# Cross-attention followed by a grouped top-k mixture-of-experts layer

A Trainium2 kernel in raw Bass, and a series of changes to it. Each change is traced through the code, then its result is given.

PE projects normalised inputs and context to queries and keys. ACT and DVE split each result into three bf16 parts, a high, a middle and a low one, and SP sends these through `qk_dram` into `stack`. For 32 pairs of a batch and two heads, PE forms the scores once for DVE's `row_max`, running `AHEAD` pairs in front, and once transposed with the negated maxima added, which ACT passes through `Exp` for the product with `vs`. Pool prepares mask biases, issues the later weight loads and forms the low parts of the expert weights; later steps route tokens to experts and accumulate their outputs. PSUM banks such as `t_ps`, `o_ps` and `m_ps` are used in turn by several steps. Only explicit semaphore waits, and each engine's own program order, keep the five engines apart.

## The inputs

The reference program's inputs, by name, type and shape:

~~~text
x: float32 [4, 256, 128]
ctx_1024: float32 [4, 256, 128]
mask_BxSxS2_ik0: int32 [4, 256, 256]
L0_xattn_w_q: float32 [128, 128]
L0_xattn_w_k: float32 [128, 128]
L0_xattn_w_v: float32 [128, 128]
L0_xattn_w_o: float32 [128, 128]
L0_xattn_b_o: float32 [128]
L0_ffn_gate_w: float32 [32, 128]
L0_ffn_gate_bias: float32 [32]
L0_ffn_expert_gate: float32 [32, 64, 128]
L0_ffn_expert_up: float32 [32, 64, 128]
L0_ffn_expert_down: float32 [32, 128, 64]
L0_ffn_shared_gate: float32 [128, 128]
L0_ffn_shared_up: float32 [128, 128]
L0_ffn_shared_down: float32 [128, 128]
~~~

## The kernel

This version passes the check below. Parts that the changes do not touch are left out, as marked.

~~~python
from contextlib import ExitStack
import numpy as np
import concourse.bass as bass
from concourse import mybir
F32 = mybir.dt.float32
F32R = mybir.dt.float32r
BF16 = mybir.dt.bfloat16
I32 = mybir.dt.int32
ALU = mybir.AluOpType
ACT = mybir.ActivationFunctionType
AX = mybir.AxisListType
P = 128
B, S, D = 4, 256, 128
H, DK = 16, 8
T = B * S
NC = T // P
QC = S // P
PAIRS = H // 2
PARTS = 3
BLOCKS = 6
STACK = BLOCKS * DK
STACKM = STACK + PARTS
HALFP = P // 2
VW = 32
VSLOT = VW // 2
E, I = 32, 64
NG, GE = 4, 8
TOPK = 8
FF = E * I + 2 * I
NI = FF // P
HALF = T // 2
HC = HALF // P
MASKED = -float(2**30)
QSCALE = float(1.0 / np.sqrt(np.float32(DK)))
EPS = 1e-5
ROUTED_SCALING = 2.5
FILL = -3.0e38
TAKEN = 3.0e38
PART_RING = 4
LAG = 2
PIECES = 4
AHEAD = 12
KSPANS = [(0, S), (S, S), (2 * S, 2 * S)]
QSPANS = [(b * S, S) for b in range(B)]
def build(nc, x, ctxT, wqT, wkT, wvT, woT, bo, maskq, maskT, gwT, gbias, wgT, wuT, wdT,
          ident, identb, sel, ones, qk_dram, m_dram, outT):
    with ExitStack() as ctx:
        def sb(name, shape, dt):
            return ctx.enter_context(nc.sbuf_tensor(name, shape, dt))
        def sb_twice(first, then):
            with ExitStack() as early:
                before = [early.enter_context(nc.sbuf_tensor(*t)) for t in first]
            return before, [sb(*t) for t in then]
        def psum(name, shape, dt=F32):
            return ctx.enter_context(nc.psum_tensor(name, shape, dt))
        def sem(name):
            return ctx.enter_context(nc.semaphore(name))
# ... lines 58 to 79 left out
        def vs_of(u):
            return vs[:, :, :, :].rearrange("p c (g u j) w -> p (c g) u j w", u=2, j=4)[:, :, u]
# ... lines 82 to 166 left out
        v_ps = sem("v_ps")
        v_ready = sem("v_ready")
        dve_step = sem("dve_step")
        s_ready = sem("s_ready")
# ... lines 171 to 207 left out
                uses += [("ntop", b + 1)]
            uses += [("o", b, 0)]
            if b >= 1:
                uses += [("xn2T", b - 1), ("logit", b - 1)]
        uses += [("wT", 0), ("o", B - 1, 1), ("on", B - 1), ("proj", B - 1), ("xn2T", B - 1), ("logit", B - 1),
                 ("eneg", 1), ("wT", 1)]
        def use(*key):
            return uses.index(tuple(key))
        pair_col = [(b, p) for b in range(B) for p in range(PAIRS)]
        NP = len(pair_col)
        def span_of(b):
            return min(b, len(KSPANS) - 1)
        def k_place(i):
            return t_ps[:, 0, 0:KSPANS[i][1]]
        def q_place(b):
            return t_ps[:, 0 if b == B - 1 else 1, 0:S]
        block = ctx.enter_context(nc.Block())
        @block.sync
        def _(sp):
            xv = x.rearrange("(c p) d -> p c d", p=P)
            sp.dma_start(x_sb[:, 0:QC, :], xv[:, 0:QC, :]).then_inc(d_x, 16)
            sp.dma_start(mq_sb[:, 0, :, :], maskq[0].rearrange("(c p) k -> p c k", p=P)).then_inc(d_mq[0], 16)
            sp.dma_start(wk_sb[:, :], wkT).then_inc(d_wk, 16)
            sp.dma_start(ctxT_sb[:, 0:S], ctxT[:, 0:S]).then_inc(d_ctx, 16)
            sp.dma_start(id_sb[:, :], ident).then_inc(d_id, 16)
            sp.dma_start(wq_sb[:, :], wqT).then_inc(d_wq, 16)
            sp.dma_start(x_sb[:, QC:NC, :], xv[:, QC:NC, :]).then_inc(d_xrest, 16)
            def to_dram(which, parts, span, part, count, block, times, out):
                t0, n = span
                src = parts[:, part:part + count, t0:t0 + n]
                if times > 1:
                    src = src.broadcast_to([P, times, n])
                sp.dma_start(qk_dram[block:block + count * times, :, which, t0:t0 + n].rearrange("c r t -> r c t"),
                             src).then_inc(out, 16)
            def k_to_dram(i):
                sp.wait_ge(k_low, i + 1)
                for block, count in ((0, 3), (3, 2), (5, 1)):
                    to_dram(1, kp, KSPANS[i], 0, count, block, 1, k_out[i])
            def q_to_dram(i):
                sp.wait_ge(q_high, 2 * i + 1)
                to_dram(0, qp, QSPANS[i], 0, 1, 0, 3, q_out[i])
                sp.wait_ge(q_high, 2 * i + 2)
                to_dram(0, qp, QSPANS[i], 1, 1, 3, 2, q_out[i])
                sp.wait_ge(q_low, i + 1)
                to_dram(0, qp, QSPANS[i], 2, 1, 5, 1, q_out[i])
            def stacks_back(b):
                t0, n = QSPANS[b]
                sp.wait_ge(k_out[span_of(b)], 48)
                sp.wait_ge(q_out[b], 48)
                src = qk_dram.rearrange("c (d j p) w t -> j (c d) (p w) t", d=DK, j=2)
                for j in range(2):
                    sp.dma_start(stack[HALFP * j:HALFP * j + STACK, :, :, t0:t0 + n].rearrange("r p w t -> r (p w) t"),
                                 src[j, :, :, t0:t0 + n]).then_inc(stack_in[b], 16)
            sp.dma_start(wv_sb[:, :], wvT).then_inc(d_wv, 16)
            sp.dma_start(idb_sb[:, :], identb).then_inc(d_idb, 16)
            k_to_dram(0)
            sp.dma_start(ctxT_sb[:, S:T], ctxT[:, S:T]).then_inc(d_ctxrest, 16)
            sp.dma_start(mq_sb[:, 1, :, :], maskq[1].rearrange("(c p) k -> p c k", p=P)).then_inc(d_mq[1], 16)
            q_to_dram(0)
            stacks_back(0)
            k_to_dram(1)
            q_to_dram(1)
            stacks_back(1)
            for b in range(B):
                sp.wait_ge(ntopT_ready, b + 1)
                sp.dma_start(m_dram[b], ntopT[:, b % 2, :]).then_inc(m_out[b], 16)
                sp.wait_ge(m_out[b], 16)
                src = m_dram[b].rearrange("(c p j) t -> j c p t", c=PARTS, j=2)
                for j in range(2):
                    sp.dma_start(stack[HALFP * j + STACK:HALFP * j + STACKM, :, 0, b * S:(b + 1) * S],
                                 src[j]).then_inc(m_in[b], 16)
                if b == 0:
                    k_to_dram(2)
                    for late in range(2, B):
                        q_to_dram(late)
                        stacks_back(late)
            for f in range(2):
                sp.wait_ge(yT_ready, f + 1)
                sp.dma_start(outT[:, f * HALF:(f + 1) * HALF], yT[:, f * HALF:(f + 1) * HALF]).then_inc(stored, 16)
            sp.wait_ge(stored, 32)
        @block.gpsimd
        def _(pool):
            nc.gpsimd.memset(minus_half[:, :], -0.5).then_inc(pool_set, 1)
            pool.wait_ge(pool_set, 1)
            for n, (a, e) in enumerate(((0, QC), (QC, NC))):
                pool.wait_ge(var_ready, n + 1)
                nc.gpsimd.tensor_tensor(rstd[:, a:e], vareps[:, a:e], minus_half[:, a:e], ALU.pow).then_inc(rstd_ready, 1)
            for u in range(2):
                v, ones_at = vs_of(u), u * VSLOT + DK
                if u:
                    nc.gpsimd.memset(v[:, :, :, 0:VSLOT], 0.0)
                nc.gpsimd.memset(v[:, :, :, ones_at:ones_at + 1], 1.0)
                nc.gpsimd.memset(v[:, :, :, ones_at + 1:VW], 0.0)
            nc.gpsimd.memset(gscore[:, :, NG:10], FILL)
            nc.gpsimd.memset(gtake[:, :, 2:8], FILL).then_inc(pool_set, 1)
            pool.wait_ge(biasq_ready, 2)
            for b in range(2, B):
                pool.wait_ge(d_mq[b], 16)
                nc.gpsimd.tensor_scalar(biasq[:, b, :, :], mq_sb[:, b, :, :], 0.0, MASKED,
                                        ALU.is_equal, ALU.mult).then_inc(biasq_ready, 1)
            pool.dma_start(w_sb[:, :], wgT).then_inc(d_wg, 16)
            for b in range(B):
                pool.wait_ge(d_mt[b], 16)
                nc.gpsimd.tensor_scalar(biast[:, b, :, :], mt_sb[:, b, :, :], 0.0, MASKED,
                                        ALU.is_equal, ALU.mult).then_inc(biast_ready, 1)
            pool.dma_start(bo_sb[:, :], bo.partition_broadcast(P)).then_inc(d_bo, 16)
            pool.dma_start(wo_sb[:, :], woT).then_inc(d_wo, 16)
            pool.dma_start(gw_sb[:, :], gwT).then_inc(d_gw, 16)
            pool.dma_start(gb_sb[:, :], gbias.partition_broadcast(P)).then_inc(d_gb, 16)
            pool.wait_ge(d_bo, 16)
            pool.wait_ge(xn_ready, NC)
            for c in range(NC):
                last = nc.gpsimd.tensor_tensor(xb_sb[:, c, :], x_sb[:, c, :], bo_sb[:, :], ALU.add)
            last.then_inc(bo_added, 1)
            pool.wait_ge(d_gw, 16)
            nc.gpsimd.tensor_copy(gwh[:, :], gw_sb[:, :]).then_inc(gw_split, 1)
            pool.wait_ge(gw_split, 1)
            nc.gpsimd.tensor_tensor(gwl[:, :], gw_sb[:, :], gwh[:, :].bitcast(F32), ALU.subtract).then_inc(gw_split, 1)
            def rstd2_step(b):
                pool.wait_ge(var2_ready, b + 1)
                cs = slice(QC * b, QC * b + QC)
                nc.gpsimd.tensor_tensor(rstd2[:, cs], vareps2[:, cs], minus_half[:, cs], ALU.pow).then_inc(rstd2_ready, 1)
            for r, (hi, lo) in enumerate(((wgh, wgl), (wuh, wul))):
                pool.wait_ge(w_rounded, PIECES * (r + 1))
                nc.gpsimd.tensor_tensor(lo[:, :], w_sb[:, :], hi[:, :].bitcast(F32), ALU.subtract).then_inc(w_split, 1)
                if r == 0:
                    pool.wait_ge(m_in[1], 32)
                    pool.wait_ge(w_split, 1)
                    pool.dma_start(w_sb[:, :], wuT).then_inc(d_wu, 16)
                    pool.wait_ge(biasq_ready, B)
                    pool.wait_ge(biast_ready, B)
                    pool.dma_start(wd_sb[:, :, :], wdT.rearrange("(c p) d -> p c d", p=P)).then_inc(d_wd, 16)
                    pool.dma_start(sel_sb, sel).then_inc(d_sel, 16)
                    rstd2_step(0)
            rstd2_step(1)
            pool.wait_ge(wd_split, PIECES)
            nc.gpsimd.tensor_tensor(wdl[:, :, :], wd_sb[:, :, :], wdh[:, :, :].bitcast(F32),
                                    ALU.subtract).then_inc(wd_split, 1)
            rstd2_step(2)
            for k in range(2 * NI):
                if k == 5:
                    rstd2_step(3)
                pool.wait_ge(hidh_ready, k + 1)
                nc.gpsimd.tensor_tensor(hidl[:, k % PART_RING, :], hid[:, k % 3, :],
                                        hidh[:, k % PART_RING, :].bitcast(F32), ALU.subtract).then_inc(hidl_ready, 1)
        @block.tensor
        def _(pe):
            def m_use(*key):
                n = use(*key)
                if n:
                    pe.wait_ge(m_read, n)
            def k_proj(i):
                t0, n = KSPANS[i]
                if i:
                    pe.wait_ge(d_ctxrest, 16)
                    pe.wait_ge(k_rest, i)
                nc.tensor.matmul(k_place(i), wk_sb[:, :], ctxT_sb[:, t0:t0 + n],
                                 start=True, stop=True).then_inc(k_ps, 1)
            def x_transposes(i):
                t0, n = QSPANS[i]
                m_use("xnT", i)
                pe.wait_ge(xn_ready, (t0 + n) // P)
                for c in range(n // P):
                    last = nc.tensor.transpose(m_ps[:, c * P:(c + 1) * P], xn[:, t0 // P + c, :], id_sb[:, :])
                last.then_inc(m_written, 1)
            def q_proj(i):
                t0, n = QSPANS[i]
                pe.wait_ge(xnT_ready, i + 1)
                if i == B - 1:
                    pe.wait_ge(k_rest, len(KSPANS))
                elif i:
                    pe.wait_ge(q_rest, i)
                nc.tensor.matmul(q_place(i), wq_sb[:, :], xnT[:, t0:t0 + n],
                                 start=True, stop=True).then_inc(q_ps, 1)
            def keep_warm(count):
                pe.wait_ge(v_ready, 4)
                for _ in range(count):
                    nc.tensor.matmul(o_ps[:, :], idb_sb[:, :], biasq[:, 0, :, :], start=True, stop=True)
            def v_proj(i):
                pe.wait_ge(v_ready if i else d_wv, 2 * i if i else 16)
                for c in range(4):
                    last = nc.tensor.matmul(o_ps[:, c * P:(c + 1) * P],
                                            ctxT_sb[:, (4 * i + c) * P:(4 * i + c + 1) * P], wv_sb[:, :],
                                            start=True, stop=True)
                last.then_inc(v_ps, 1)
            def scores(n):
                b, p = pair_col[n]
                t0 = b * S
                r = 2 * (n % 2)
                if n >= 2:
                    pe.wait_ge(top_ready, n - 1)
                if p == 0:
                    pe.wait_ge(biasq_ready, b + 1)
                    pe.wait_ge(stack_in[b], 32)
                for j in range(2):
                    nc.tensor.matmul(s_ps[:, r + j, :], idb_sb[:, :], biasq[:, b, :, :],
                                     start=True, stop=False, skip_group_check=True)
                for c in range(QC):
                    for j in range(2):
                        rows = slice(HALFP * j, HALFP * j + STACK)
                        last = nc.tensor.matmul(s_ps[:, r + j, c * S:(c + 1) * S],
                                                stack[rows, p, 0, t0 + c * P:t0 + (c + 1) * P],
                                                stack[rows, p, 1, t0:t0 + S],
                                                start=False, stop=True, skip_group_check=True)
                last.then_inc(s_ready, 1)
            def scores_t(n):
                b, p = pair_col[n]
                t0 = b * S
                if n == 0:
                    pe.wait_ge(k_rest, len(KSPANS))
                    pe.wait_ge(q_rest, B)
                    pe.wait_ge(d_ones, 32)
                if p == 0:
                    pe.wait_ge(biast_ready, b + 1)
                    pe.wait_ge(m_in[b], 32)
                for j in range(2):
                    if n >= 1:
                        pe.wait_ge(p_ready, 2 * n - 1 + j)
                    nc.tensor.matmul(t_ps[:, j, :], idb_sb[:, :], biast[:, b, :, :],
                                     start=True, stop=False, skip_group_check=True)
                    rows = slice(HALFP * j, HALFP * j + STACKM)
                    for c in range(QC):
                        last = nc.tensor.matmul(t_ps[:, j, c * S:(c + 1) * S],
                                                stack[rows, p, 1, t0 + c * P:t0 + (c + 1) * P],
                                                stack[rows, p, 0, t0:t0 + S],
                                                start=False, stop=True, skip_group_check=True)
                    last.then_inc(t_ready, 1)
            def pv(q):
                b, g, u = q // 4, q // 2 % 2, q % 2
                pe.wait_ge(p_ready, 4 * q + 4)
                if q == 0:
                    pe.wait_ge(v_ready, 4)
                    pe.wait_ge(pool_set, 2)
                if b >= 1 and u == 0:
# ... lines 442 to 451 left out
            def ntop_transpose(b):
                m_use("ntop", b)
                pe.wait_ge(ntop_ready, b + 1)
                for c in range(QC):
                    last = nc.tensor.transpose(m_psb[0:PARTS * H, c * P:(c + 1) * P], ntop[:, c, :, :], idb_sb[:, :])
                last.then_inc(m_written, 1)
            def o_transpose(b, half):
                m_use("o", b, half)
                pe.wait_ge(oT_ready, 2 * b + half + 1)
                for c in range(QC):
                    last = nc.tensor.transpose(m_ps[:, c * P:(c + 1) * P], oT[:, half, c * P:(c + 1) * P], id_sb[:, :])
                last.then_inc(m_written, 1)
            def on_transpose(b):
                m_use("on", b)
                pe.wait_ge(o_ready, 2 * b + 2)
                for c in range(QC):
                    last = nc.tensor.transpose(m_ps[:, c * P:(c + 1) * P], o_sb[:, QC * b + c, :], id_sb[:, :])
                last.then_inc(m_written, 1)
# ... lines 470 to 478 left out
            def xn2_transpose(b):
                m_use("xn2T", b)
                pe.wait_ge(xn2_ready, b + 1)
                for c in range(QC):
                    last = nc.tensor.transpose(m_ps[:, c * P:(c + 1) * P], xn2[:, QC * b + c, :], id_sb[:, :])
                last.then_inc(m_written, 1)
            def logits(b):
# ... lines 486 to 492 left out
                nc.tensor.matmul(out, gwh[:, :], xl[:, t], start=False, stop=False)
                nc.tensor.matmul(out, gwl[:, :], xh[:, t], start=False, stop=True).then_inc(m_written, 1)
            def eneg_transpose(f):
                m_use("eneg", f)
# ... lines 497 to 508 left out
            def y_bank(f):
                return o_ps if f == 0 else m_ps
            def residual(f):
# ... lines 512 to 517 left out
                for c in range(HC):
                    nc.tensor.matmul(y_bank(f)[:, c * P:(c + 1) * P], x1[:, HC * f + c, :], id_sb[:, :],
                                     start=(c == 0), stop=False, skip_group_check=True)
            def gate_up(k):
                f, i = divmod(k, NI)
# ... lines 523 to 526 left out
                if k == 0:
                    pe.wait_ge(top_ready, NP)
                    pe.wait_ge(p_ready, 2 * NP)
                    pe.wait_ge(w_split, 2)
                    pe.wait_ge(d_sel, 16)
                for r, (hi, lo, ready, free) in enumerate(((wgh, wgl, g_ready, gate_ready),
                                                           (wuh, wul, u_ready, gu_ready))):
                    if k >= 2:
                        pe.wait_ge(free, k - 1)
                    out = s_ps[:, 2 * r + k % 2, :]
                    nc.tensor.matmul(out, hi[:, w], xh[:, t], start=True, stop=False)
                    nc.tensor.matmul(out, hi[:, w], xl[:, t], start=False, stop=False)
                    nc.tensor.matmul(out, lo[:, w], xh[:, t], start=False, stop=True).then_inc(ready, 1)
                if i < NI - 1:
                    if i == 0:
                        pe.wait_ge(wT_ready, f + 1)
                    if k >= 2:
                        pe.wait_ge(hid_ready, k - 1)
                    nc.tensor.matmul(t_ps[:, k % 2, :], sel_sb[:, w], wT[:, t],
                                     start=True, stop=True).then_inc(wb_ready, 1)
            def down(k):
                f, i = divmod(k, NI)
                pe.wait_ge(hidh_ready, k + 1)
                if k == 0:
                    pe.wait_ge(wd_split, PIECES + 1)
                out, h, l = y_bank(f)[:, :], hidh[:, k % PART_RING, :], hidl[:, k % PART_RING, :]
                nc.tensor.matmul(out, wdh[:, i, :], h, start=False, stop=False, skip_group_check=True)
                nc.tensor.matmul(out, wdl[:, i, :], h, start=False, stop=False, skip_group_check=True)
                pe.wait_ge(hidl_ready, k + 1)
                nc.tensor.matmul(out, wdh[:, i, :], l, start=False, stop=(i == NI - 1),
                                 skip_group_check=True).then_inc(down_done, 1)
            pe.wait_ge(d_wk, 16)
            pe.wait_ge(d_ctx, 16)
            k_proj(0)
            pe.wait_ge(d_id, 16)
            x_transposes(0)
            pe.wait_ge(d_wq, 16)
            q_proj(0)
            k_proj(1)
            v_proj(0)
            x_transposes(1)
            k_proj(2)
            q_proj(1)
            pe.wait_ge(d_idb, 16)
            for n in range(AHEAD):
                scores(n)
                if n == PAIRS + 1:
                    ntop_transpose(0)
                    v_proj(1)
                    x_transposes(2)
                    q_proj(2)
                if n == PAIRS + 2:
                    keep_warm(12)
                    x_transposes(3)
                    keep_warm(4)
                    q_proj(3)
            for n in range(NP):
                b, p = pair_col[n]
                if n >= 1 and n + AHEAD < NP:
                    scores(n + AHEAD)
                scores_t(n)
                if n == 0:
                    scores(AHEAD)
                if n >= 2 and n % 2 == 0:
                    pv(n // 2 - 1)
                if (b, p) == (B - 1, 0):
                    eneg_transpose(0)
                if b >= 1 and p == 1:
                    o_transpose(b - 1, 1)
                if b >= 1 and p == 2:
# ... lines 597 to 621 left out
        def _(act):
            def high_part(i, ps, place, span, parts, high, scale):
                t0, n = span
                act.wait_ge(ps, i + 1)
                nc.scalar.activation(parts[:, 0, t0:t0 + n], place, ACT.Copy, scale=scale).then_inc(high, 1)
            def mid_part(i, span, parts, high, rest_ready, rest):
                t0, n = span
                act.wait_ge(rest_ready, i + 1)
                nc.scalar.activation(parts[:, 1, t0:t0 + n], rest[:, 0:n], ACT.Copy).then_inc(high, 1)
            def v_copy(i):
                act.wait_ge(v_ps, i + 1)
                for u in range(2):
                    src = o_ps[:, :].rearrange("p (c u j d) -> p c u j d", u=2, j=4, d=DK)[:, :, u]
                    nc.scalar.activation(vs_of(u)[:, 8 * i:8 * i + 8, :, u * VSLOT:u * VSLOT + DK], src,
                                         ACT.Copy).then_inc(v_ready, 1)
            def xnT_copy(i):
                t0, n = QSPANS[i]
                act.wait_ge(m_written, use("xnT", i) + 1)
                nc.scalar.activation(xnT[:, t0:t0 + n], m_ps[:, 0:n], ACT.Copy).then_inc(m_read, 1)
                act.wait_ge(m_read, use("xnT", i) + 1)
                act.sem_inc(xnT_ready, 1)
            def ntopT_copy(b):
                act.wait_ge(m_written, use("ntop", b) + 1)
                if b >= 2:
                    act.wait_ge(m_out[b - 2], 16)
                nc.scalar.activation(ntopT[:, b % 2, :], m_psb[0:PARTS * H, 0:S], ACT.Copy).then_inc(m_read, 1)
                act.wait_ge(m_read, use("ntop", b) + 1)
                act.sem_inc(ntopT_ready, 1)
            def exp(n):
                if n >= 4:
                    act.wait_ge(pv_done, (n - 4) // 2 + 1)
                for j in range(2):
                    act.wait_ge(t_ready, 2 * n + j + 1)
                    nc.scalar.activation(prob[:, n % 4, j, :, :].rearrange("p c q -> p (c q)"), t_ps[:, j, :],
                                         ACT.Exp).then_inc(p_ready, 1)
            def oT_copy(h):
                act.wait_ge(pv_done, 2 * h + 2)
                if h >= 2:
                    act.wait_ge(m_written, use("o", h // 2 - 1, h % 2) + 1)
                nc.scalar.activation(oT[:, h % 2, :], o_ps[:, h % 2 * S:(h % 2 + 1) * S], ACT.Copy).then_inc(oT_ready, 1)
            def onT_copy(b):
                act.wait_ge(m_written, use("on", b) + 1)
                nc.scalar.activation(onT[:, :], m_ps[:, 0:S], ACT.Copy).then_inc(m_read, 1)
                act.wait_ge(m_read, use("on", b) + 1)
                act.sem_inc(onT_ready, 1)
            def xh_copy(b):
                act.wait_ge(m_written, use("xn2T", b) + 1)
                nc.scalar.activation(xh[:, b * S:(b + 1) * S], m_ps[:, 0:S], ACT.Copy).then_inc(xh_ready, 1)
            def eneg_step(b):
                act.wait_ge(m_written, use("logit", b) + 1)
                nc.scalar.activation(eneg[0:E, b * S:(b + 1) * S], m_ps[0:E, 0:S], ACT.Exp, scale=-1.0).then_inc(m_read, 1)
                act.wait_ge(m_read, use("logit", b) + 1)
                act.sem_inc(eneg_ready, 1)
            def wT_copy(f):
                act.wait_ge(m_written, use("wT", f) + 1)
                nc.scalar.activation(wT[:, f * HALF:(f + 1) * HALF], m_psb[0:PARTS * E, 0:HALF], ACT.Copy).then_inc(m_read, 1)
                act.wait_ge(m_read, use("wT", f) + 1)
                act.sem_inc(wT_ready, 1)
            def w_high(r, i):
                if i == 0:
                    act.wait_ge((d_wg, d_wu)[r], 16)
                c = slice(i * FF // PIECES, (i + 1) * FF // PIECES)
                nc.scalar.activation((wgh, wuh)[r][:, c], w_sb[:, c], ACT.Copy).then_inc(w_rounded, 1)
            def silu(k):
                act.wait_ge(g_ready, k + 1)
                if k >= 3:
                    act.wait_ge(gu_ready, k - 2)
                nc.scalar.activation(gate[:, k % 3, :], s_ps[:, k % 2, :], ACT.Silu).then_inc(gate_ready, 1)
            def hidden_high(k):
                act.wait_ge(hid_ready, k + 1)
                if k >= PART_RING:
                    act.wait_ge(down_done, k - PART_RING + 1)
                nc.scalar.activation(hidh[:, k % PART_RING, :], hid[:, k % 3, :], ACT.Copy).then_inc(hidh_ready, 1)
            def wd_high(i):
                if i == 0:
                    for out in q_out + k_out:
                        act.wait_ge(out, 48)
                    act.wait_ge(v_ps, 2)
                    act.wait_ge(d_wd, 16)
                c = slice(i * FF // PIECES, (i + 1) * FF // PIECES)
                nc.scalar.activation(wdh[:, :, :].rearrange("p c d -> p (c d)")[:, c],
                                     wd_sb[:, :, :].rearrange("p c d -> p (c d)")[:, c], ACT.Copy).then_inc(wd_split, 1)
            def y_copy(f):
                act.wait_ge(down_done, (f + 1) * NI)
                bank = o_ps if f == 0 else m_ps
                nc.scalar.activation(yT[:, f * HALF:(f + 1) * HALF], bank[:, :], ACT.Copy).then_inc(yT_ready, 1)
            def k_high_part(i):
                high_part(i, k_ps, k_place(i), KSPANS[i], kp, k_high, 1.0)
            def k_mid_part(i):
                mid_part(i, KSPANS[i], kp, k_high, k_rest, rest_k)
            def q_high_part(i):
                high_part(i, q_ps, q_place(i), QSPANS[i], qp, q_high, QSCALE)
            def q_mid_part(i):
                mid_part(i, QSPANS[i], qp, q_high, q_rest, rest_q[:, i % 2, :])
            for i in range(2):
                k_high_part(i)
                k_mid_part(i)
                xnT_copy(i)
                q_high_part(i)
                q_mid_part(i)
            v_copy(0)
            k_high_part(2)
            act.wait_ge(stack_in[0], 32)
            for b in range(2, B):
                act.dma_start(mq_sb[:, b, :, :], maskq[b].rearrange("(c p) k -> p c k", p=P)).then_inc(d_mq[b], 16)
            for b in range(B):
                act.dma_start(mt_sb[:, b, :, :], maskT[b].rearrange("(c p) k -> p c k", p=P)).then_inc(d_mt[b], 16)
            for j in range(2):
                act.dma_start(stack[HALFP * j + STACK:HALFP * j + STACKM, :, 1, :],
                              ones.rearrange("c (p t) -> c p t", p=PAIRS)).then_inc(d_ones, 16)
            ntopT_copy(0)
            v_copy(1)
            xnT_copy(2)
            k_mid_part(2)
            q_high_part(2)
            q_mid_part(2)
            xnT_copy(3)
            q_high_part(3)
            q_mid_part(3)
            for n in range(NP):
                b, p = pair_col[n]
                exp(n)
                if n >= 4 and n % 4 == 0:
                    oT_copy(n // 4 - 1)
                if 2 <= n < 2 + PIECES:
                    w_high(0, n - 2)
                if 12 <= n < 12 + PIECES:
                    w_high(1, n - 12)
                if 16 <= n < 16 + PIECES:
                    wd_high(n - 16)
                if b >= 1 and p == 2:
                    onT_copy(b - 1)
                if p == 4 and b + 1 < B:
                    ntopT_copy(b + 1)
                if b >= 1 and p == 6:
                    xh_copy(b - 1)
                if b >= 1 and p == 7:
                    eneg_step(b - 1)
            wT_copy(0)
            oT_copy(NP // 4 - 1)
            steps = {2: lambda: onT_copy(B - 1), 6: lambda: xh_copy(B - 1), 7: lambda: eneg_step(B - 1),
                     NI - 1: lambda: wT_copy(1)}
            steps[NI + LAG] = lambda: y_copy(0)
            for k in range(2 * NI + 1):
                if k < 2 * NI:
# ... lines 767 to 773 left out
        def _(dve):
            chain = [0]
            def link(ins):
                chain[0] += 1
                ins.then_inc(dve_step, 1)
                dve.wait_ge(dve_step, chain[0])
            def bias_q(b):
                dve.wait_ge(d_mq[b], 16)
                link(nc.vector.tensor_scalar(biasq[:, b, :, :], mq_sb[:, b, :, :], 0.0, MASKED,
                                             ALU.is_equal, ALU.mult))
                dve.sem_inc(biasq_ready, 1)
            def keys_left(b):
                if b >= 2:
                    dve.wait_ge(biasq_ready, b + 1)
                cs = slice(QC * b, QC * b + QC)
                link(nc.vector.tensor_reduce(top_bias[:, cs], biasq[:, b, :, :], AX.X, ALU.max))
                link(nc.vector.tensor_scalar(any_key[:, cs], top_bias[:, cs], MASKED, None, ALU.is_gt))
            def moments(a, e, src, st, mv, ve, ready):
# ... lines 792 to 797 left out
                nc.vector.tensor_scalar(ve[:, a:e], mv[:, a:e, 1], EPS, None, ALU.add).then_inc(ready, 1)
            def normalise(i):
                a, e = QSPANS[i][0] // P, sum(QSPANS[i]) // P
                dve.wait_ge(rstd_ready, min(i, 1) + 1)
                link(nc.vector.tensor_tensor(rs[:, a:e], rstd[:, a:e], any_key[:, a:e], ALU.mult))
                for c in range(a, e):
                    nc.vector.tensor_scalar(xn[:, c, :], x_sb[:, c, :], mean_var[:, c, 0:1], rs[:, c:c + 1],
                                            ALU.subtract, ALU.mult).then_inc(xn_ready, 1)
            def rest_step(i, place, span, parts, high, rest_ready, rest, scale):
                t0, n = span
                dve.wait_ge(high, 2 * i + 1)
                nc.vector.scalar_tensor_tensor(out=rest[:, 0:n], in0=place, scalar=scale,
                                               in1=parts[:, 0, t0:t0 + n], op0=ALU.mult,
                                               op1=ALU.subtract).then_inc(rest_ready, 1)
            def low_step(i, span, parts, high, rest_ready, rest, low):
                t0, n = span
                dve.wait_ge(high, 2 * i + 2)
                dve.wait_ge(rest_ready, i + 1)
                nc.vector.tensor_tensor(parts[:, 2, t0:t0 + n], rest[:, 0:n], parts[:, 1, t0:t0 + n],
                                        ALU.subtract).then_inc(low, 1)
            def row_max(n):
                b, p = pair_col[n]
                r = 2 * (n % 2)
                dve.wait_ge(s_ready, n + 1)
                nc.vector.tensor_reduce(top[:, b, :, 2 * p:2 * p + 2].rearrange("q c j -> q j c"),
                                        s_ps[:, r:r + 2, :].rearrange("q j (c k) -> q j c k", c=QC),
                                        AX.X, ALU.max).then_inc(top_ready, 1)
            def minus_top(b):
                dve.wait_ge(top_ready, PAIRS * (b + 1))
                if b >= 1:
                    dve.wait_ge(m_written, use("ntop", b - 1) + 1)
                link(nc.vector.tensor_scalar(ntop[:, :, 0, :], top[:, b, :, :], -1.0, None, ALU.mult))
                link(nc.vector.scalar_tensor_tensor(out=top_rest[:, :, :], in0=top[:, b, :, :], scalar=-1.0,
                                                    in1=ntop[:, :, 0, :], op0=ALU.mult, op1=ALU.subtract))
                link(nc.vector.tensor_copy(ntop[:, :, 1, :], top_rest[:, :, :]))
                nc.vector.tensor_tensor(ntop[:, :, 2, :], top_rest[:, :, :], ntop[:, :, 1, :],
                                        ALU.subtract).then_inc(ntop_ready, 1)
# ... lines 835 to 853 left out
            def x1_moments(b):
                moments(QC * b, QC * b + QC, x1, stats2, mean_var2, vareps2, var2_ready)
            def normalise2(b):
                dve.wait_ge(rstd2_ready, b + 1)
                for c in range(QC * b, QC * b + QC):
                    last = nc.vector.tensor_scalar(xn2[:, c, :], x1[:, c, :], mean_var2[:, c, 0:1],
                                                   rstd2[:, c:c + 1], ALU.subtract, ALU.mult)
                last.then_inc(xn2_ready, 1)
            def xl_step(b):
                dve.wait_ge(xh_ready, b + 1)
                t = slice(b * S, (b + 1) * S)
                link(nc.vector.tensor_tensor(xl[:, t], m_ps[:, 0:S], xh[:, t].bitcast(F32), ALU.subtract))
                dve.sem_inc(m_read, 1)
                dve.sem_inc(xl_ready, 1)
            def routing(f):
# ... lines 869 to 882 left out
                def best_of_groups():
                    for c in chunks:
                        for g in range(NG):
                            last = nc.vector.max(gtop[:, c, g, :], choice[:, c, g * GE:(g + 1) * GE])
                    link(last)
                def group_scores():
                    link(nc.vector.tensor_tensor(gscore[:, cs, 0:NG], gtop[:, cs, :, 0], gtop[:, cs, :, 1], ALU.add))
                    for c in chunks:
                        last = nc.vector.max(gbest[:, c, :], gscore[:, c, :])
                    link(last)
                    link(nc.vector.tensor_copy(gtake[:, cs, 0:2], gbest[:, cs, 0:2]))
# ... lines 894 to 908 left out
                def chosen_scores():
                    link(nc.vector.scalar_tensor_tensor(out=wsel[:, cs, :], in0=eleft[:, cs, :], scalar=TAKEN,
                                                        in1=score[:, cs, :], op0=ALU.is_equal, op1=ALU.mult))
                    link(nc.vector.tensor_reduce(wsum[:, cs], wsel[:, cs, :], AX.X, ALU.add))
                    link(nc.vector.tensor_scalar(wsum[:, cs], wsum[:, cs], 1e-20, None, ALU.add))
                    link(nc.vector.reciprocal(winv[:, cs], wsum[:, cs]))
# ... lines 915 to 920 left out
                def weight_parts():
                    link(nc.vector.tensor_copy(parts[:, :, 1, :], wrest[:, cs, :]))
                    nc.vector.tensor_tensor(parts[:, :, 2, :], wrest[:, cs, :], parts[:, :, 1, :],
                                            ALU.subtract).then_inc(wparts_ready, 1)
                return [scores_step, best_of_groups, group_scores, chosen_groups, chosen_experts, chosen_scores,
                        weights, weight_parts]
            def hidden(k):
# ... lines 928 to 932 left out
                routed = i < NI - 1
                dst = gu[:, k % 2, :] if routed else hid[:, k % 3, :]
                nc.vector.tensor_tensor(dst, s_ps[:, 2 + k % 2, :], gate[:, k % 3, :], ALU.mult).then_inc(gu_ready, 1)
                dve.wait_ge(gu_ready, k + 1)
                if not routed:
                    dve.sem_inc(hid_ready, 1)
                    return
                dve.wait_ge(wb_ready, f * (NI - 1) + i + 1)
                nc.vector.tensor_tensor(hid[:, k % 3, :], t_ps[:, k % 2, :], gu[:, k % 2, :], ALU.mult).then_inc(hid_ready, 1)
            def k_rest_step(i):
                rest_step(i, k_place(i), KSPANS[i], kp, k_high, k_rest, rest_k, 1.0)
            def k_low_step(i):
                low_step(i, KSPANS[i], kp, k_high, k_rest, rest_k, k_low)
            def q_rest_step(i):
                rest_step(i, q_place(i), QSPANS[i], qp, q_high, q_rest, rest_q[:, i % 2, :], QSCALE)
            def q_low_step(i):
                low_step(i, QSPANS[i], qp, q_high, q_rest, rest_q[:, i % 2, :], q_low)
            dve.wait_ge(d_x, 16)
            moments(0, QC, x_sb, stats, mean_var, vareps, var_ready)
            bias_q(0)
            keys_left(0)
            normalise(0)
            k_rest_step(0)
            k_low_step(0)
            dve.wait_ge(d_xrest, 16)
            moments(QC, NC, x_sb, stats, mean_var, vareps, var_ready)
            q_rest_step(0)
            q_low_step(0)
            bias_q(1)
            keys_left(1)
            normalise(1)
            k_rest_step(1)
            k_low_step(1)
            q_rest_step(1)
            q_low_step(1)
            for n in range(PAIRS):
                row_max(n)
            minus_top(0)
            keys_left(2)
            normalise(2)
            k_rest_step(2)
            row_max(PAIRS)
            q_rest_step(2)
            k_low_step(2)
            q_low_step(2)
            keys_left(3)
            normalise(3)
            row_max(PAIRS + 1)
            q_rest_step(3)
            row_max(PAIRS + 2)
            q_low_step(3)
            row_max(PAIRS + 3)
            for n in range(NP):
                b, p = pair_col[n]
                if n + AHEAD < NP:
                    row_max(n + AHEAD)
                    if (n + AHEAD) % PAIRS == PAIRS - 1:
                        minus_top((n + AHEAD) // PAIRS)
                if b >= 1 and p == 1:
                    divide(b - 1, 1)
                if b >= 1 and p == 3:
                    x1_add(b - 1)
                    x1_moments(b - 1)
                if b >= 1 and p == 5:
                    normalise2(b - 1)
                if p == 5:
                    divide(b, 0)
# ... lines 1000 to 1011 left out
_OUT = "outT"
def kernel(**inputs):
# ... lines 1014 to 1018 left out
    def in_turn(w):
        return w.reshape(2, 4, 2, DK, D).transpose(0, 2, 1, 3, 4).reshape(D, D)
    def by_feature(w):
        return in_turn(w).reshape(PAIRS, 2, DK, D).transpose(3, 2, 1, 0).reshape(D, D)
    select = np.zeros((PARTS, E, NI - 1, 2, I), bf)
    for i in range(NI - 1):
# ... lines 1025 to 1049 left out
    args = [nc.dram_tensor(k, v.shape, mybir.dt.from_np(v.dtype), kind="ExternalInput").ap()
            for k, v in arrays.items()]
    scratch = [nc.dram_tensor("qk_blocks", [BLOCKS, P, 2, T], BF16, kind="Internal").ap(),
               nc.dram_tensor("maxima", [B, PARTS * H, S], BF16, kind="Internal").ap()]
    out = nc.dram_tensor(_OUT, [D, T], F32, kind="ExternalOutput").ap()
# ... lines 1055 to 1058 left out
~~~

## The check

Each version is built for the chip and then run in the instruction-level simulator with its race detector on. The run must end, and the outputs must be finite and agree with the reference within bounds. A version can fail by a data race (a PSUM bank conflict among them), a semaphore race, a deadlock, NaN or inf, wrong values, a read of memory that it has not written, or a refusal by the build. The simulator fills memory that was never written with NaN and refuses most reads of bytes that still belong to an earlier tile.

## Change 1, to the kernel above

~~~diff
--- before.py
+++ after.py
@@ -268,6 +268,7 @@
             k_to_dram(1)
             q_to_dram(1)
             stacks_back(1)
+            k_to_dram(2)
             for b in range(B):
                 sp.wait_ge(ntopT_ready, b + 1)
                 sp.dma_start(m_dram[b], ntopT[:, b % 2, :]).then_inc(m_out[b], 16)
@@ -277,7 +278,6 @@
                     sp.dma_start(stack[HALFP * j + STACK:HALFP * j + STACKM, :, 0, b * S:(b + 1) * S],
                                  src[j]).then_inc(m_in[b], 16)
                 if b == 0:
-                    k_to_dram(2)
                     for late in range(2, B):
                         q_to_dram(late)
                         stacks_back(late)
@@ -305,7 +305,6 @@
                 pool.wait_ge(d_mq[b], 16)
                 nc.gpsimd.tensor_scalar(biasq[:, b, :, :], mq_sb[:, b, :, :], 0.0, MASKED,
                                         ALU.is_equal, ALU.mult).then_inc(biasq_ready, 1)
-            pool.dma_start(w_sb[:, :], wgT).then_inc(d_wg, 16)
             for b in range(B):
                 pool.wait_ge(d_mt[b], 16)
                 nc.gpsimd.tensor_scalar(biast[:, b, :, :], mt_sb[:, b, :, :], 0.0, MASKED,
@@ -319,6 +318,12 @@
             for c in range(NC):
                 last = nc.gpsimd.tensor_tensor(xb_sb[:, c, :], x_sb[:, c, :], bo_sb[:, :], ALU.add)
             last.then_inc(bo_added, 1)
+            pool.wait_ge(stack_in[B - 1], 32)
+            pool.dma_start(w_sb[:, :], wgT).then_inc(d_wg, 16)
+            pool.wait_ge(biasq_ready, B)
+            pool.wait_ge(biast_ready, B)
+            pool.dma_start(wd_sb[:, :, :], wdT.rearrange("(c p) d -> p c d", p=P)).then_inc(d_wd, 16)
+            pool.dma_start(sel_sb, sel).then_inc(d_sel, 16)
             pool.wait_ge(d_gw, 16)
             nc.gpsimd.tensor_copy(gwh[:, :], gw_sb[:, :]).then_inc(gw_split, 1)
             pool.wait_ge(gw_split, 1)
@@ -331,13 +336,8 @@
                 pool.wait_ge(w_rounded, PIECES * (r + 1))
                 nc.gpsimd.tensor_tensor(lo[:, :], w_sb[:, :], hi[:, :].bitcast(F32), ALU.subtract).then_inc(w_split, 1)
                 if r == 0:
-                    pool.wait_ge(m_in[1], 32)
                     pool.wait_ge(w_split, 1)
                     pool.dma_start(w_sb[:, :], wuT).then_inc(d_wu, 16)
-                    pool.wait_ge(biasq_ready, B)
-                    pool.wait_ge(biast_ready, B)
-                    pool.dma_start(wd_sb[:, :, :], wdT.rearrange("(c p) d -> p c d", p=P)).then_inc(d_wd, 16)
-                    pool.dma_start(sel_sb, sel).then_inc(d_sel, 16)
                     rstd2_step(0)
             rstd2_step(1)
             pool.wait_ge(wd_split, PIECES)
@@ -379,10 +379,6 @@
                     pe.wait_ge(q_rest, i)
                 nc.tensor.matmul(q_place(i), wq_sb[:, :], xnT[:, t0:t0 + n],
                                  start=True, stop=True).then_inc(q_ps, 1)
-            def keep_warm(count):
-                pe.wait_ge(v_ready, 4)
-                for _ in range(count):
-                    nc.tensor.matmul(o_ps[:, :], idb_sb[:, :], biasq[:, 0, :, :], start=True, stop=True)
             def v_proj(i):
                 pe.wait_ge(v_ready if i else d_wv, 2 * i if i else 16)
                 for c in range(4):
@@ -572,13 +568,11 @@
                 scores(n)
                 if n == PAIRS + 1:
                     ntop_transpose(0)
+                if n == PAIRS + 2:
                     v_proj(1)
                     x_transposes(2)
                     q_proj(2)
-                if n == PAIRS + 2:
-                    keep_warm(12)
                     x_transposes(3)
-                    keep_warm(4)
                     q_proj(3)
             for n in range(NP):
                 b, p = pair_col[n]
@@ -729,13 +723,13 @@
             for j in range(2):
                 act.dma_start(stack[HALFP * j + STACK:HALFP * j + STACKM, :, 1, :],
                               ones.rearrange("c (p t) -> c p t", p=PAIRS)).then_inc(d_ones, 16)
+            k_mid_part(2)
             ntopT_copy(0)
             v_copy(1)
             xnT_copy(2)
-            k_mid_part(2)
             q_high_part(2)
+            xnT_copy(3)
             q_mid_part(2)
-            xnT_copy(3)
             q_high_part(3)
             q_mid_part(3)
             for n in range(NP):
@@ -743,12 +737,12 @@
                 exp(n)
                 if n >= 4 and n % 4 == 0:
                     oT_copy(n // 4 - 1)
-                if 2 <= n < 2 + PIECES:
-                    w_high(0, n - 2)
-                if 12 <= n < 12 + PIECES:
-                    w_high(1, n - 12)
-                if 16 <= n < 16 + PIECES:
-                    wd_high(n - 16)
+                if 6 <= n < 6 + PIECES:
+                    w_high(0, n - 6)
+                if 14 <= n < 14 + PIECES:
+                    w_high(1, n - 14)
+                if 18 <= n < 18 + PIECES:
+                    wd_high(n - 18)
                 if b >= 1 and p == 2:
                     onT_copy(b - 1)
                 if p == 4 and b + 1 < B:
@@ -967,21 +961,21 @@
             q_low_step(1)
             for n in range(PAIRS):
                 row_max(n)
+                if n == 1:
+                    k_rest_step(2)
+                if n == 5:
+                    k_low_step(2)
             minus_top(0)
-            keys_left(2)
-            normalise(2)
-            k_rest_step(2)
             row_max(PAIRS)
+            for b in range(2, B):
+                keys_left(b)
+                normalise(b)
             q_rest_step(2)
-            k_low_step(2)
             q_low_step(2)
-            keys_left(3)
-            normalise(3)
-            row_max(PAIRS + 1)
             q_rest_step(3)
-            row_max(PAIRS + 2)
             q_low_step(3)
-            row_max(PAIRS + 3)
+            for n in range(PAIRS + 1, AHEAD):
+                row_max(n)
             for n in range(NP):
                 b, p = pair_col[n]
                 if n + AHEAD < NP:
~~~

The change issues `k_to_dram(2)` and the `w_sb`, `wd_sb` and `sel_sb` loads at other points, drops `keep_warm`, and reorders the projection steps among PE, ACT and DVE. Two things are to be checked: whether the waits left before the `wd_sb` and `sel_sb` loads cover every earlier user of those bytes, and whether the new orders of `k_mid_part(2)`, `k_low_step(2)` and `row_max` form no cycle of waits.

Directly before the `wd_sb` load stand, as in the kernel above, `pool.wait_ge(biasq_ready, B)` and `pool.wait_ge(biast_ready, B)`; they point to bytes that the masks held before, though the declarations are left out. `biasq_ready` gets two increments from DVE's `bias_q` and two from Pool; `biast_ready` gets four from Pool. Each such step reads `mq_sb` or `mt_sb` after its load, so counts of 4 end all use of the masks. The removed `m_in[1]` counted copies into `stack`; `stack_in[B - 1]` at 32 now implies `k_low` 3 and `q_low` 4, every projection consumed. Both loads follow the earlier users.

`scores(0)` to `scores(7)` need `stack_in[0]`, `biasq_ready` 1 and `top_ready` n - 1, nothing of key span 2. ACT's `k_high_part(2)` gives `k_high` 5; `k_rest_step(2)` after `row_max(1)` gives `k_rest` 3; `k_mid_part(2)` gives `k_high` 6 to `k_low_step(2)` after `row_max(5)`. SP's `k_to_dram(2)` thus gets `k_low` 3 before `minus_top(0)` runs. `row_max(PAIRS)` frees `scores(10)`, and `q_proj(2)` and `q_proj(3)` follow it without `row_max(9)`. No circle closes.

Verdict: it passes the check.

Result: the version passed the check.

## Change 2, on top of change 1

~~~diff
--- before.py
+++ after.py
@@ -268,7 +268,6 @@
             k_to_dram(1)
             q_to_dram(1)
             stacks_back(1)
-            k_to_dram(2)
             for b in range(B):
                 sp.wait_ge(ntopT_ready, b + 1)
                 sp.dma_start(m_dram[b], ntopT[:, b % 2, :]).then_inc(m_out[b], 16)
@@ -278,6 +277,7 @@
                     sp.dma_start(stack[HALFP * j + STACK:HALFP * j + STACKM, :, 0, b * S:(b + 1) * S],
                                  src[j]).then_inc(m_in[b], 16)
                 if b == 0:
+                    k_to_dram(2)
                     for late in range(2, B):
                         q_to_dram(late)
                         stacks_back(late)
@@ -305,6 +305,7 @@
                 pool.wait_ge(d_mq[b], 16)
                 nc.gpsimd.tensor_scalar(biasq[:, b, :, :], mq_sb[:, b, :, :], 0.0, MASKED,
                                         ALU.is_equal, ALU.mult).then_inc(biasq_ready, 1)
+            pool.dma_start(w_sb[:, :], wgT).then_inc(d_wg, 16)
             for b in range(B):
                 pool.wait_ge(d_mt[b], 16)
                 nc.gpsimd.tensor_scalar(biast[:, b, :, :], mt_sb[:, b, :, :], 0.0, MASKED,
@@ -723,8 +724,8 @@
             for j in range(2):
                 act.dma_start(stack[HALFP * j + STACK:HALFP * j + STACKM, :, 1, :],
                               ones.rearrange("c (p t) -> c p t", p=PAIRS)).then_inc(d_ones, 16)
+            ntopT_copy(0)
             k_mid_part(2)
-            ntopT_copy(0)
             v_copy(1)
             xnT_copy(2)
             q_high_part(2)
@@ -961,15 +962,14 @@
             q_low_step(1)
             for n in range(PAIRS):
                 row_max(n)
-                if n == 1:
-                    k_rest_step(2)
-                if n == 5:
-                    k_low_step(2)
             minus_top(0)
+            k_rest_step(2)
+            keys_left(2)
+            normalise(2)
+            k_low_step(2)
             row_max(PAIRS)
-            for b in range(2, B):
-                keys_left(b)
-                normalise(b)
+            keys_left(3)
+            normalise(3)
             q_rest_step(2)
             q_low_step(2)
             q_rest_step(3)
~~~

The change returns `k_to_dram(2)` to the `b == 0` branch, adds a `w_sb` load from `wgT` before the `biast` steps, and reorders the `k_mid_part(2)`, `k_rest_step(2)` and `k_low_step(2)` calls. Two things are to be checked: whether `w_high`'s wait on `d_wg` covers every DMA that writes `wgT` into `w_sb`, and whether `k_low_step(2)` before `row_max(PAIRS)` can always be reached by `k_mid_part(2)`.

Pool loads `wgT` into `w_sb` twice, before the `biast` loop and after `pool.wait_ge(stack_in[B - 1], 32)`; each adds 16 to `d_wg`, 32 in all. The first has landed by `pool.wait_ge(d_bo, 16)`: the `bo_sb` load is behind it on Pool's queue, and the Trainium skill, page "DMA: Bandwidth & Descriptors", says an engine's increment lands after its earlier writes. So `d_wg` is 16 before the second load starts. `w_high(0, 0)` at n = 6 waits for 16 only, and reads `w_sb` unordered against the second load: a data race. Equal bytes make this read harmless on a chip. The `wuT` load is not ordered behind the second load either, but it follows `w_rounded` 4, after these reads.

`k_low_step(2)` needs `k_high` 6 from `k_mid_part(2)`, which follows `ntopT_copy(0)`. That needs `ntop_transpose(0)` after `scores(9)`, which waits for `top_ready` 8, `row_max(7)`. `minus_top(0)` and `k_rest_step(2)` precede `k_low_step(2)`, so this place holds.

Verdict: it fails with a data race.

Result: the version failed with a data race.

~~~text
RaceCondition: Single-core race (core 0)
READ(w_sb) without proper synchronization with prior op WRITE(w_sb) that updates loaded_wg to 32, but this READ only waited on loaded_wg >= 16. The prior op is SDMA packets on SWDGE queue 0 (qPoolDynamic) engines 0,1,2,3,4,5,6,7,8,9,10,11,12,13,14,15 (#5 on engine 0).
Prior Instruction I-184 :  PL DMACopy wait:S[stacks_loaded3]>=32 out=[dt.float32@w_sb_set:[[2176, 128], [1, 2176]]] in=[dt.float32@in_wgT_set:[[2176, 128], [1, 2176]]] queue=qPoolDynamic mode=Copy oob_is_err=True cce_op=AluOpType.bypass single_packet=False ant_dge_precooked=False  update:S[loaded_wg]+=16
Current Instruction I-1741 : ACT Activation wait:S[loaded_wg]>=16 out=[dt.float32r@wgh_set:[[2176, 128], [1, 544]]] in=[dt.float32@w_sb_set:[[2176, 128], [1, 544]], 0, 1, 0] func=ActivationFunctionType.Copy  update:S[w_rounded]++1
~~~

## Change 3, on top of change 1

~~~diff
--- before.py
+++ after.py
@@ -373,10 +373,8 @@
             def q_proj(i):
                 t0, n = QSPANS[i]
                 pe.wait_ge(xnT_ready, i + 1)
-                if i == B - 1:
-                    pe.wait_ge(k_rest, len(KSPANS))
-                elif i:
-                    pe.wait_ge(q_rest, i)
+                if i >= 2:
+                    pe.wait_ge(q_rest, i - 1)
                 nc.tensor.matmul(q_place(i), wq_sb[:, :], xnT[:, t0:t0 + n],
                                  start=True, stop=True).then_inc(q_ps, 1)
             def v_proj(i):
@@ -714,7 +712,6 @@
                 q_high_part(i)
                 q_mid_part(i)
             v_copy(0)
-            k_high_part(2)
             act.wait_ge(stack_in[0], 32)
             for b in range(2, B):
                 act.dma_start(mq_sb[:, b, :, :], maskq[b].rearrange("(c p) k -> p c k", p=P)).then_inc(d_mq[b], 16)
@@ -723,6 +720,7 @@
             for j in range(2):
                 act.dma_start(stack[HALFP * j + STACK:HALFP * j + STACKM, :, 1, :],
                               ones.rearrange("c (p t) -> c p t", p=PAIRS)).then_inc(d_ones, 16)
+            k_high_part(2)
             k_mid_part(2)
             ntopT_copy(0)
             v_copy(1)
@@ -963,7 +961,7 @@
                 row_max(n)
                 if n == 1:
                     k_rest_step(2)
-                if n == 5:
+                if n == 3:
                     k_low_step(2)
             minus_top(0)
             row_max(PAIRS)
~~~

The change has `q_proj` wait for `q_rest` at `i - 1` from `i = 2` on, in place of its former waits, and moves `k_high_part(2)` and `k_low_step(2)`. Two things are to be checked: whether each `q_proj` write to `t_ps` is ordered after the last reads of that place by ACT and DVE, and whether `k_high_part(2)` behind the `stack_in[0]` wait closes no cycle.

`q_place` gives `q_proj(0)`, `q_proj(1)` and `q_proj(2)` the same columns of `t_ps[:, 1]`, and `q_proj(3)` columns of `t_ps[:, 0]`, last filled by `k_proj(2)`. Each also waits for `xnT_ready` at i + 1, which ACT increments in `xnT_copy(i)`. In ACT's order `xnT_copy(1)` follows `q_mid_part(0)`, which waits for `q_rest` 1; `xnT_copy(2)` follows `q_mid_part(1)`, waiting for `q_rest` 2; `xnT_copy(3)` follows `k_mid_part(2)`, waiting for `k_rest` 3. Each of those DVE rest steps had waited for the high part's increment, so both readers have ended before PE writes the place again. `q_rest_step(2)` reads the other bank than `q_proj(3)` writes.

`stack_in[0]` at 32 rests on `k_low` 1, `q_high` 2 and `q_low` 1, steps of span 0 that precede ACT's wait and `row_max(0)`. `scores(0)` to `scores(3)` need no key span 2. `k_high_part(2)` gives `k_high` 5 to `k_rest_step(2)`, its `k_rest` 3 frees `k_mid_part(2)`, and `k_high` 6 frees `k_low_step(2)`. No cycle closes.

Verdict: it passes the check.

Result: the version passed the check.

## Change 4, on top of change 1

~~~diff
--- before.py
+++ after.py
@@ -714,7 +714,6 @@
                 q_high_part(i)
                 q_mid_part(i)
             v_copy(0)
-            k_high_part(2)
             act.wait_ge(stack_in[0], 32)
             for b in range(2, B):
                 act.dma_start(mq_sb[:, b, :, :], maskq[b].rearrange("(c p) k -> p c k", p=P)).then_inc(d_mq[b], 16)
@@ -723,13 +722,15 @@
             for j in range(2):
                 act.dma_start(stack[HALFP * j + STACK:HALFP * j + STACKM, :, 1, :],
                               ones.rearrange("c (p t) -> c p t", p=PAIRS)).then_inc(d_ones, 16)
+            k_high_part(2)
             k_mid_part(2)
             ntopT_copy(0)
             v_copy(1)
             xnT_copy(2)
+            k_mid_part(2)
             q_high_part(2)
+            q_mid_part(2)
             xnT_copy(3)
-            q_mid_part(2)
             q_high_part(3)
             q_mid_part(3)
             for n in range(NP):
@@ -963,7 +964,7 @@
                 row_max(n)
                 if n == 1:
                     k_rest_step(2)
-                if n == 5:
+                if n == 3:
                     k_low_step(2)
             minus_top(0)
             row_max(PAIRS)
~~~

The change moves `k_high_part(2)` behind ACT's DMAs, adds a `k_mid_part(2)` call after `xnT_copy(2)`, puts `q_mid_part(2)` before `xnT_copy(3)`, and runs `k_low_step(2)` after `row_max(3)`. Two things are to be checked: whether every write of `kp` part 1 is ordered against its reads by `k_low_step(2)` and `k_to_dram(2)`, and whether `q_mid_part(2)`'s wait on `q_rest` can be met before `xnT_copy(3)`.

The first `k_mid_part(2)` writes `kp` part 1 and raises `k_high` to 6. `k_low_step(2)` reads it and raises `k_low` to 3; SP's `k_to_dram(2)` then issues three DMAs reading parts 0 to 2, 0 to 1 and 0, counted on `k_out[2]`. ACT passes `ntopT_copy(0)`, `v_copy(1)` and `xnT_copy(2)` and calls `k_mid_part(2)` again, whose only wait, `k_rest` 3, is already met. DVE's read is ordered, since `ntopT_copy(0)` needs `minus_top(0)`, which stands behind `k_low_step(2)`. The DMA reads are not: ACT waits on `k_out[2]` only in `wd_high`, at n = 18. The second write of part 1 therefore races with the reads of the first two DMAs. `rest_k` still holds what `k_rest_step(2)` wrote, so a chip would store equal bytes; only the check's rule is broken.

`q_mid_part(2)` needs `q_rest` 3 from `q_rest_step(2)`, which needs `q_high` 5 from `q_high_part(2)`, just before it on ACT. That needs `q_proj(2)`, which PE issues ahead of `x_transposes(3)`. Nothing there needs `xnT_copy(3)`, so this place holds.

Verdict: it fails with a data race.

Result: the version failed with a data race.

~~~text
RaceCondition: Single-core race (core 0)
WRITE(kp) without proper synchronization with prior op READ(kp) that updates k_parts_in_dram2 to 16, but this WRITE only waited on k_parts_in_dram2 >= 0. The prior op is SDMA packets on HWDGE queue of SP (qSPDynamicHW) engines 0,1,2,3,4,5,6,7,8,9,10,11,12,13,14,15 (#27 on engine 0).
Prior Instruction I-92 :  SP DMACopy wait:S[k_low]>=3 out=[dt.bfloat16@qk_blocks_set+1536:[[2048, 128], [262144, 3], [1, 512]]] in=[dt.bfloat16@kp_set+512:[[3072, 128], [1024, 3], [1, 512]]] queue=qSPDynamicHW mode=Copy oob_is_err=True cce_op=AluOpType.bypass single_packet=False ant_dge_precooked=True  update:S[k_parts_in_dram2]+=16
[cut]
~~~

## Change 5, on top of change 3

~~~diff
--- before.py
+++ after.py
@@ -220,7 +220,7 @@
         def k_place(i):
             return t_ps[:, 0, 0:KSPANS[i][1]]
         def q_place(b):
-            return t_ps[:, 0 if b == B - 1 else 1, 0:S]
+            return t_ps[:, 1, b % 2 * S:(b % 2 + 1) * S]
         block = ctx.enter_context(nc.Block())
         @block.sync
         def _(sp):
~~~

The change places all four `q_proj` outputs in bank 1 of `t_ps`, alternating between its two halves by the parity of `b`. Two things are to be checked: whether each half is fully read by `q_high_part` and `q_rest_step` before a later `q_proj` overwrites it, and whether `q_proj(3)` cannot write the bank while `q_rest_step(2)` reads its other half.

`q_place` puts `q_proj(0)` and `q_proj(2)` in columns 0 to 255 of `t_ps[:, 1]`, `q_proj(1)` and `q_proj(3)` in columns 256 to 511. `q_proj(2)` waits for `q_rest` 1 and `q_proj(3)` for `q_rest` 2, the rest steps that read the same half. Each rest step had waited for its high part, `q_high` 1 or 3, so ACT's read of that half has ended too. No half is overwritten early.

The two halves are 512 fp32 values, one 2 KiB bank. `q_high_part(2)` raises `q_high` to 5, which starts DVE's `q_rest_step(2)` on the first half. ACT's next step is `xnT_copy(3)`, ahead of `q_mid_part(2)`, so `xnT_ready` reaches 4 without waiting for `q_rest` 3. `x_transposes(3)` awaits `xn_ready` 8, from `normalise(3)`, which precedes `q_rest_step(2)` on DVE. With `q_rest` 2 already there, PE may run `q_proj(3)` into the second half during DVE's read. The Trainium skill, page "PSUM — Partial Sum Buffer", makes two engines in one bank and quadrant a collision even at disjoint columns, so a chip can be harmed as well.

Verdict: it fails with a data race.

Result: the version failed with a data race.

~~~text
PsumBankConflict: PSUM bank conflict (core 0): PE WRITE(t_ps) and the earlier DVE READ(t_ps) both use PSUM bank 5, partitions 0-31, and nothing orders them: the earlier instruction is DVE instruction #64 and engine PE is only synchronized with DVE instructions through #63. Two engines may not access one 2048-byte PSUM bank within the same 32-partition quadrant at the same time, reads included and whether or not their bytes overlap (here partitions 0-127 on DVE and 0-127 on PE): the bank is one single-ported RAM per partition and the hardware does not arbitrate. On trn2 the NEFF runs to completion and NRT reports TRAINIUM_NC_ERROR_TYPE_PSUM_COLLISION (NRT_EXEC_COMPLETED_WITH_ERR, code 1004), a colliding read can return corrupted data and a colliding Activation or DVE write is mostly dropped; measured for every pairing of a PE write, an Activation read or write and a DVE read or write in one block, clean across quadrants and across banks. Order the two with a semaphore wait, or put them on different banks. (neuron-cc's scheduler fences such pairs, in a pass concourse does not run; Tile serializes the accesses to each PSUM bank.)
[cut]
~~~
